# Rework of the last block's second matmul, its PSUM evacuation and the final output stores

A Trainium2 kernel in raw Bass, reviewed for correctness before it was run.

## The reference

~~~python
import numpy as np
import jax
import jax.numpy as jnp
def _softmax(x, axis=-1):
    return jax.nn.softmax(x, axis=axis)
def _gelu(x):
    return jax.nn.gelu(x, approximate=True)
def _silu(x):
    return jax.nn.silu(x)
def _sigmoid(x):
    return jax.nn.sigmoid(x)
def _layernorm(x, axis=-1, eps=1e-05):
    m = jnp.mean(x, axis=axis, keepdims=True)
    v = jnp.var(x, axis=axis, keepdims=True)
    return (x - m) / jnp.sqrt(v + eps)
def _scatter_add(tgt, idx, src, axis=0):
    return tgt.at[idx].add(src)
def _segment_sum(src, seg, n):
    return jax.ops.segment_sum(src, seg, n)
kernel_name = 'mk_adaln_ffn_d1_seqx_r4_23ee62'
def setup_inputs(seed: int=0):
    np.random.seed(seed)
    _w = jnp.asarray
    def _rec_inputs():
        import jax
        import jax.numpy as jnp
        _rk = jax.random.key(seed)
        x = -0.0003929 + 0.9999 * jax.random.normal(jax.random.fold_in(_rk, 1), (2, 1024, 256), jnp.float32)
        _lenS = 1024 - jax.random.randint(jax.random.fold_in(_rk, 7), (2,), 0, max(1, 1024 // 4) + 1, jnp.int32)
        _lenS2 = 1024 - jax.random.randint(jax.random.fold_in(_rk, 8), (2,), 0, max(1, 1024 // 4) + 1, jnp.int32)
        cond_256 = -0.0209273 + 1.04763 * jax.random.normal(jax.random.fold_in(_rk, 11), (2, 64), jnp.float32)
        return (x, cond_256)
    x, cond_256 = _rec_inputs()
    def _L0_cond_setup():
        import jax, jax.numpy as jnp
        import numpy as np
        EPS = 1e-08
        def hamilton(q1, q2):
            w1, x1, y1, z1 = (q1[..., i, :] for i in range(4))
            w2, x2, y2, z2 = (q2[..., i, :] for i in range(4))
            w = w1 * w2 - x1 * x2 - y1 * y2 - z1 * z2
            x = w1 * x2 + x1 * w2 + y1 * z2 - z1 * y2
            y = w1 * y2 - x1 * z2 + y1 * w2 + z1 * x2
            z = w1 * z2 + x1 * y2 - y1 * x2 + z1 * w2
            return jnp.stack([w, x, y, z], axis=-2)
        def _normalize(q):
            return q / jnp.sqrt(jnp.sum(q * q, axis=0, keepdims=True) + EPS)
        key = jax.random.key(seed)
        k1, k2, k3, k4 = jax.random.split(key, 4)
        B, T, d_model = (4, 1024, 256)
        quat_dim = d_model // 4
        x = jax.random.normal(k1, (B, T, d_model), dtype=jnp.float32)
        q_left = jax.random.normal(k2, (4, quat_dim), dtype=jnp.float32)
        q_right = jax.random.normal(k3, (4, quat_dim), dtype=jnp.float32)
        spectral_gate = jax.random.uniform(k4, (1, 1, 1, quat_dim), dtype=jnp.float32)
        return {'x': x, 'q_left': q_left, 'q_right': q_right, 'spectral_gate': spectral_gate}
    _L0_cond_all = _L0_cond_setup()
    _L0_cond_in = {k: v for k, v in _L0_cond_all.items() if k in ('q_right', 'spectral_gate')}
    del _L0_cond_all
    def _L0_ffn_setup():
        import jax, jax.numpy as jnp
        import numpy as np
        E = 8
        key = jax.random.key(seed)
        k0, k1, k2, k3 = jax.random.split(key, 4)
        B, S, H, F = (4, 1024, 256, 1024)
        x = jax.random.normal(k0, (B, S, H), jnp.float32)
        Wr = jax.random.normal(k1, (E, H), jnp.float32) * 0.02
        W1 = jax.random.normal(k2, (E, H, F), jnp.float32) * 0.02
        b1 = jnp.zeros((E, F), jnp.float32)
        W2 = jax.random.normal(k3, (E, F, H), jnp.float32) * 0.02
        b2 = jnp.zeros((E, H), jnp.float32)
        return {'x': x, 'Wr': Wr, 'W1': W1, 'b1': b1, 'W2': W2, 'b2': b2}
    _L0_ffn_all = _L0_ffn_setup()
    _L0_ffn_in = {k: v for k, v in _L0_ffn_all.items() if k in ('Wr', 'W1', 'b1', 'W2', 'b2')}
    del _L0_ffn_all
    return {'x': x, 'cond_256': cond_256, 'L0_cond_q_right': _L0_cond_in['q_right'], 'L0_cond_spectral_gate': _L0_cond_in['spectral_gate'], 'L0_ffn_Wr': _L0_ffn_in['Wr'], 'L0_ffn_W1': _L0_ffn_in['W1'], 'L0_ffn_b1': _L0_ffn_in['b1'], 'L0_ffn_W2': _L0_ffn_in['W2'], 'L0_ffn_b2': _L0_ffn_in['b2']}
def reference(x, cond_256, L0_cond_q_right, L0_cond_spectral_gate, L0_ffn_Wr, L0_ffn_W1, L0_ffn_b1, L0_ffn_W2, L0_ffn_b2):
    import jax
    import jax.numpy as jnp
    def _L0_cond_ref(x, q_left, q_right, spectral_gate):
        import jax, jax.numpy as jnp
        import numpy as np
        EPS = 1e-08
        def hamilton(q1, q2):
            w1, x1, y1, z1 = (q1[..., i, :] for i in range(4))
            w2, x2, y2, z2 = (q2[..., i, :] for i in range(4))
            w = w1 * w2 - x1 * x2 - y1 * y2 - z1 * z2
            x = w1 * x2 + x1 * w2 + y1 * z2 - z1 * y2
            y = w1 * y2 - x1 * z2 + y1 * w2 + z1 * x2
            z = w1 * z2 + x1 * y2 - y1 * x2 + z1 * w2
            return jnp.stack([w, x, y, z], axis=-2)
        def _normalize(q):
            return q / jnp.sqrt(jnp.sum(q * q, axis=0, keepdims=True) + EPS)
        B, T, d_model = x.shape
        quat_dim = d_model // 4
        x_quat = x.reshape(B, T, 4, quat_dim)
        x_spectral = jnp.fft.fft(x_quat, axis=1)
        x_filtered = jnp.fft.ifft(x_spectral * spectral_gate, axis=1).real.astype(x.dtype)
        q_left_n = _normalize(q_left)
        q_right_n = _normalize(q_right)
        conj_sign = jnp.array([1.0, -1.0, -1.0, -1.0], dtype=x.dtype)[:, None]
        q_right_conj = q_right_n * conj_sign
        x_right = hamilton(x_filtered, q_right_conj)
        x_rotated = hamilton(q_left_n, x_right)
        return x_rotated.reshape(B, T, d_model)
    def _L0_ffn_ref(x, Wr, W1, b1, W2, b2):
        import jax, jax.numpy as jnp
        import numpy as np
        E = 8
        B, S, H = x.shape
        xf = x.reshape(-1, H)
        probs = jax.nn.softmax(xf @ Wr.T, axis=-1)
        eid = E - 1
        h = jax.nn.gelu(xf @ W1[eid] + b1[eid], approximate=False)
        y = (h @ W2[eid] + b2[eid]) * probs[:, eid:eid + 1]
        return y.reshape(B, S, H)
    x = x + _L0_ffn_ref(_L0_cond_ref(x, cond_256, L0_cond_q_right, L0_cond_spectral_gate), L0_ffn_Wr, L0_ffn_W1, L0_ffn_b1, L0_ffn_W2, L0_ffn_b2)
    return x
_drawn_inputs = setup_inputs
def setup_inputs(seed=0):
    import zlib
    import numpy as np
    out = dict(_drawn_inputs(seed))
    spreads = {'L0_ffn_b1': (0.0, 0.8), 'L0_ffn_b2': (0.0, 0.613)}
    factors = {'cond_256': 4.916,
     'L0_cond_q_right': 4.464,
     'L0_cond_spectral_gate': 7.619,
     'L0_ffn_Wr': 8.0,
     'L0_ffn_W1': 4.579,
     'L0_ffn_W2': 4.243}
    for name, (base, spread) in spreads.items():
        noise = np.random.default_rng([zlib.crc32(name.encode()), seed]).standard_normal(out[name].shape)
        drawn = base * np.exp(spread * noise) if base else spread * noise
        out[name] = jnp.asarray(drawn.astype(out[name].dtype))
    for name, factor in factors.items():
        out[name] = (out[name] * factor).astype(out[name].dtype)
    return out
~~~

## The kernel before

This version passed the check below.

~~~python
from contextlib import ExitStack
import numpy as np
import concourse.bass as bass
from concourse import mybir
F32 = mybir.dt.float32
F32R = mybir.dt.float32r
ALU = mybir.AluOpType
ACT = mybir.ActivationFunctionType
AX = mybir.AxisListType
P = 128
EPS = 1e-8
def rotation_terms():
    w, x, y, z = range(4)
    B = [[(w, 1), (x, 1), (y, 1), (z, 1)],
         [(x, -1), (w, 1), (z, -1), (y, 1)],
         [(y, -1), (z, 1), (w, 1), (x, -1)],
         [(z, -1), (y, -1), (x, 1), (w, 1)]]
    J = [[0, -1, -1, -1], [1, 0, -1, 1], [1, 1, 0, -1], [1, -1, 1, 0]]
    component = np.zeros((4, 4, 4), int)
    sign = np.zeros((4, 4, 4), np.float32)
    for o in range(4):
        for c in range(4):
            terms = [B[o][c]] + [(B[k][c][0], J[o][k] * B[k][c][1]) for k in range(4) if k != o]
            for t, (q, s) in enumerate(terms):
                component[o, c, t], sign[o, c, t] = q, s
    return component, sign
def adaln_ffn(nc, x, small, W1_first, W1_rest, W2, b2, out):
    n_batch, n_seq, C = x.shape
    F = W1_first.shape[2] + W1_rest.shape[2]
    LANES = C // 4
    BLOCK = 512
    N_BLOCKS = n_batch * n_seq // BLOCK
    LAST = N_BLOCKS - 1
    TT = BLOCK // P
    SQ = 32
    QUADS = P // SQ
    KC = C // P
    FT = F // P
    SLOTS = 4
    LAG = 2
    N_QUAT = 4 + 16 + 1
    NE = (small.shape[1] - KC * N_QUAT - 16 - FT) // KC
    WARM_UP = 7
    CHUNK = 2 * P
    N_CHUNKS = F // CHUNK
    W2_TILES = 2
    assert C == KC * P == CHUNK and KC == 2 and FT == 2 * N_CHUNKS and N_CHUNKS == 4
    x_blocks = x.rearrange("a (b p j) c -> (a b) p j c", p=P, j=TT)
    x_squares = x.rearrange("a (b t n) (q c) -> (a b) q t n c", t=SQ, n=QUADS * TT, q=QUADS)
    out_blocks = out.rearrange("a (b p j) c -> (a b) p j c", p=P, j=TT)
    with ExitStack() as ctx:
        def sb(name, shape, dt=F32):
            return ctx.enter_context(nc.sbuf_tensor(name, shape, dt))
        def sem(name):
            return ctx.enter_context(nc.semaphore(name))
        ident = sb("ident", [P, P])
        lane_eye = sb("lane_eye", [P, SQ])
        AT_SIGNS = KC * N_QUAT
        AT_ROUTER = AT_SIGNS + 16
        AT_B1 = AT_ROUTER + KC * NE
        quats = sb("quats", [P, AT_B1 + FT])
        lane_quats = quats[:, 0:AT_SIGNS].rearrange("p (k n) -> p k n", k=KC)
        left_terms = lane_quats[:, :, 0:4]
        right_terms = lane_quats[:, :, 4:20]
        gate = lane_quats[:, :, 20:21]
        signs = quats[:, AT_SIGNS:AT_ROUTER]
        wr_cols = quats[:, AT_ROUTER:AT_B1].rearrange("p (k e) -> p k e", k=KC)
        b1_cols = quats[:, AT_B1:]
        squares = sb("squares", [P, KC, 2 + 1 + 4 + 1])
        norms = sb("norms", [P, 2, KC])
        inv_norms = sb("inv_norms", [P, 2, KC])
        minus_half = sb("minus_half", [P, 2, KC])
        signed = sb("signed", [P, KC, 16])
        terms = sb("terms", [P, KC * 4, 4])
        M = sb("M", [P, KC, 4])
        gated = sb("gated", [P, KC, 4])
        R_raw = sb("R_raw", [P, KC * 4, SQ])
        inv_both = sb("inv_both", [P, KC])
        R = sb("R", [P, KC * 4, SQ])
        w1_raw = sb("w1_raw", [P, KC, F])
        b2_all = sb("b2_all", [P, C])
        w2 = sb("w2", [P, FT, C])
        w1_hi = sb("w1_hi", [P, KC, F], F32R)
        w1_lo = sb("w1_lo", [P, KC, F], F32R)
        wr_wide = sb("wr_wide", [P, KC, SQ])
        w2_parts = sb("w2_parts", [P, FT, 2, C], F32R)
        x_in = sb("x_in", [P, TT, C])
        x_sq = sb("x_sq", [P, QUADS * TT, LANES])
        xT = sb("xT", [P, KC, BLOCK])
        xT_hi = [sb(f"xT_hi{i}", [P, KC, BLOCK], F32R) for i in range(2)]
        xT_lo = [sb(f"xT_lo{i}", [P, KC, BLOCK], F32R) for i in range(2)]
        h_all = sb("h_all", [P, SLOTS, BLOCK])
        h_hi = sb("h_hi", [P, SLOTS, BLOCK], F32R)
        h_lo = sb("h_lo", [P, SLOTS, BLOCK], F32R)
        logits_wide = sb("logits_wide", [P, TT, SQ])
        logits = logits_wide[:, :, 0:NE]
        logit_max = sb("logit_max", [P, TT])
        shifted = sb("shifted", [P, TT, NE])
        e_const = sb("e_const", [P, 1])
        exps = sb("exps", [P, TT, NE])
        exp_sum = sb("exp_sum", [P, TT])
        inv_sum = sb("inv_sum", [P, TT])
        prob = sb("prob", [P, TT])
        rest = sb("rest", [P, TT, C])
        part = sb("part", [P, TT, C])
        y = sb("y", [P, TT, C])
        warm = sb("warm", [P, P])
        gelu_scratch = sb("gelu_scratch", [P, 1])
        acc = [ctx.enter_context(nc.psum_tensor(f"acc{j}", [P, 512], F32)) for j in range(TT)]
        acc_high = [bank[:, 0:C] for bank in acc]
        acc_low = [bank[:, C:2 * C] for bank in acc]
        pre = [ctx.enter_context(nc.psum_tensor(f"pre{i}", [P, 512], F32)) for i in range(2)]
        lT_bank = ctx.enter_context(nc.psum_tensor("lT_bank", [P, 512], F32))
        extra = ctx.enter_context(nc.psum_tensor("extra", [P, 512], F32))
        logitsT = lT_bank[:, 0:P].rearrange("p (j t) -> p j t", j=TT)
        HALF = BLOCK // 2
        xT_ps = [bank[:, :].rearrange("p (k t) -> p k t", k=KC) for bank in acc[2:]]
        wr_ps = extra[:, 0:KC * NE].rearrange("p (k e) -> p k e", k=KC)
        first_fold_banks = [bank[:, 0:CHUNK] for bank in acc[:KC]]
        fold_banks = [None] + [bank[:, :].rearrange("p (k f) -> p k f", k=KC) for bank in (lT_bank, extra, acc[3])]
        q_loaded = sem("q_loaded")
        first_x_loaded = [sem(f"first_x_loaded{i}") for i in range(2)]
        w1_loaded = [sem(f"w1_loaded{i}") for i in range(2)]
        w2_loaded = [sem(f"w2_loaded{i}") for i in range(FT // W2_TILES)]
        b2_loaded = sem("b2_loaded")
        x_loaded = sem("x_loaded")
        x_sq_loaded = sem("x_sq_loaded")
        stored = sem("stored")
        warm_zeroed = sem("warm_zeroed")
        zeroed = sem("zeroed")
        ident_ready = sem("ident_ready")
        consts_ready = sem("consts_ready")
        wr_padded = sem("wr_padded")
        step = sem("step")
        norms_ready = sem("norms_ready")
        inv_norms_ready = sem("inv_norms_ready")
        R_raw_ready = sem("R_raw_ready")
        R_ready = sem("R_ready")
        folded = sem("folded")
        wr_folded = sem("wr_folded")
        wr_ready = sem("wr_ready")
        xT_copied = sem("xT_copied")
        w1_first_hi_ready = sem("w1_first_hi_ready")
        w1_first_lo_ready = sem("w1_first_lo_ready")
        w1_hi_ready = sem("w1_hi_ready")
        w1_lo_ready = sem("w1_lo_ready")
        w2_hi_ready = sem("w2_hi_ready")
        w2_lo_ready = sem("w2_lo_ready")
        first_x_turned = sem("first_x_turned")
        x_turned = sem("x_turned")
        xT_hi_ready = sem("xT_hi_ready")
        xT_lo_ready = sem("xT_lo_ready")
        logitsT_done = sem("logitsT_done")
        logits_turned = sem("logits_turned")
        max_ready = sem("max_ready")
        shifted_ready = sem("shifted_ready")
        exps_ready = sem("exps_ready")
        sum_ready = sem("sum_ready")
        inv_sum_ready = sem("inv_sum_ready")
        prob_ready = sem("prob_ready")
        rest_ready = sem("rest_ready")
        pre_done = sem("pre_done")
        h_hi_ready = sem("h_hi_ready")
        h_ready = sem("h_ready")
        h_lo_ready = sem("h_lo_ready")
        acc_done = sem("acc_done")
        tile_done = sem("tile_done")
        part_ready = sem("part_ready")
        y_ready = sem("y_ready")
        block = ctx.enter_context(nc.Block())
        def chunk(i):
            return slice(i * CHUNK, (i + 1) * CHUNK)
        def store(engine, j):
            engine.wait_ge(y_ready, TT * LAST + j + 1)
            engine.dma_start(out_blocks[LAST, :, j, :], y[:, j, :]).then_inc(stored, 16)
        @block.sync
        def _(sp):
            sp.dma_start(w1_raw[:, :, chunk(0)], W1_first).then_inc(w1_loaded[0], 16)
            for i in range(2):
                tiles = slice(i * TT // 2, (i + 1) * TT // 2)
                sp.dma_start(x_in[:, tiles, :], x_blocks[0, :, tiles, :]).then_inc(first_x_loaded[i], 16)
            sp.dma_start(w1_raw[:, :, CHUNK:], W1_rest).then_inc(w1_loaded[1], 16)
            for i in range(FT // W2_TILES):
                tiles = slice(i * W2_TILES, (i + 1) * W2_TILES)
                sp.dma_start(w2[:, tiles, :], W2[i]).then_inc(w2_loaded[i], 16)
            def load_squares(b):
                for q in range(QUADS):
                    sp.dma_start(x_sq[q * SQ:(q + 1) * SQ, :, :], x_squares[b, q]).then_inc(x_sq_loaded, 16)
            load_squares(1)
            sp.dma_start(b2_all[:, :], b2.to_broadcast([P, C])).then_inc(b2_loaded, 16)
            for b in range(N_BLOCKS):
                if b > 0:
                    sp.wait_ge(y_ready, TT * b)
                    sp.dma_start(out_blocks[b - 1], y[:, :, :]).then_inc(stored, 16)
                if b + 2 < N_BLOCKS:
                    sp.wait_ge(x_turned, KC * (b + 1))
                    load_squares(b + 2)
                if b < LAST:
                    sp.wait_ge(rest_ready, TT * (b + 1))
                    sp.dma_start(x_in[:, :, :], x_blocks[b + 1]).then_inc(x_loaded, 16)
            for j in range(0, TT, 2):
                store(sp, j)
            sp.wait_ge(stored, 16 * (LAST + TT))
        @block.gpsimd
        def _(pool):
            nc.gpsimd.memset(ident[:, :], 0.0).then_inc(zeroed, 1)
            pool.wait_ge(zeroed, 1)
            nc.gpsimd.affine_select(out=ident[:, :], in_=ident[:, :], compare_op=ALU.not_equal, fill=1.0,
                                    base=0, pattern=[[-1, P]], channel_multiplier=1).then_inc(ident_ready, 1)
            nc.gpsimd.memset(minus_half[:, :, :], -0.5).then_inc(consts_ready, 1)
            nc.gpsimd.memset(e_const[:, :], float(np.e)).then_inc(consts_ready, 1)
            nc.gpsimd.memset(wr_wide[:, :, :], 0.0).then_inc(wr_padded, 1)
            pool.wait_ge(consts_ready, 2)
            pool.wait_ge(norms_ready, 2)
            nc.gpsimd.tensor_tensor(inv_norms[:, :, :], norms[:, :, :], minus_half[:, :, :],
                                    ALU.pow).then_inc(inv_norms_ready, 1)
            for b in range(N_BLOCKS):
                pool.wait_ge(max_ready, b + 1)
                nc.gpsimd.tensor_tensor(shifted[:, :, :], logits,
                                        logit_max[:, :].unsqueeze(2).to_broadcast([P, TT, NE]),
                                        ALU.subtract).then_inc(shifted_ready, 1)
                pool.wait_ge(shifted_ready, b + 1)
                nc.gpsimd.tensor_tensor(exps[:, :, :], e_const[:, :].unsqueeze(2).to_broadcast([P, TT, NE]),
                                        shifted[:, :, :], ALU.pow).then_inc(exps_ready, 1)
        @block.scalar
        def _(act):
            act.dma_start(quats[:, :], small).then_inc(q_loaded, 16)
            act.wait_ge(warm_zeroed, 1)
            nc.scalar.activation(gelu_scratch[:, :], warm[:, 0:1], ACT.Gelu)
            def split_x(b, k):
                act.wait_ge(x_turned, KC * (b - 1) + k + 1)
                nc.scalar.activation(xT_hi[b % 2][:, k, :], xT[:, k, :], ACT.Copy).then_inc(xT_hi_ready, 1)
            def split_first_x(half):
                act.wait_ge(first_x_turned, half + 1)
                nc.scalar.activation(xT_hi[0][:, :, half * HALF:(half + 1) * HALF], xT_ps[half],
                                     ACT.Copy).then_inc(xT_hi_ready, 1)
            def split_w1(i):
                act.wait_ge(folded, KC * (i + 1))
                nc.scalar.activation(w1_hi[:, :, chunk(i)], fold_banks[i], ACT.Copy).then_inc(w1_hi_ready, 1)
            def take_router():
                act.wait_ge(wr_folded, 1)
                act.wait_ge(wr_padded, 1)
                nc.scalar.activation(wr_wide[:, :, 0:NE], wr_ps, ACT.Copy).then_inc(wr_ready, 1)
            def copy_first_x(half):
                act.wait_ge(xT_lo_ready, half + 1)
                nc.scalar.activation(xT[:, :, half * HALF:(half + 1) * HALF], xT_ps[half],
                                     ACT.Copy).then_inc(xT_copied, 1)
            def gelu(b, f):
                act.wait_ge(pre_done, FT * b + f + 1)
                if f >= SLOTS:
                    act.wait_ge(acc_done, (FT - 1) * b + f + 1 - SLOTS)
                elif b > 0 and f == SLOTS - 1:
                    act.wait_ge(tile_done, TT * b)
                elif b > 0:
                    act.wait_ge(acc_done, (FT - 1) * (b - 1) + FT + f + 1 - SLOTS)
                s = f % SLOTS
                nc.scalar.activation(h_hi[:, s, :], pre[f % 2][:, :], ACT.Gelu,
                                     bias=b1_cols[:, f:f + 1]).then_inc(h_hi_ready, 1)
                if b == 0 and f == 0:
                    split_w1(1)
                nc.scalar.activation(h_all[:, s, :], pre[f % 2][:, :], ACT.Gelu,
                                     bias=b1_cols[:, f:f + 1]).then_inc(h_ready, 1)
            for half in range(2):
                split_first_x(half)
            take_router()
            for half in range(2):
                copy_first_x(half)
            for b in range(N_BLOCKS):
                for f in range(FT):
                    gelu(b, f)
                    if b == 0 and f == 0:
                        split_w1(2)
                        split_w1(3)
                    if f == 4 and b < LAST:
                        for k in range(KC):
                            split_x(b + 1, k)
            for j in range(1, TT, 2):
                store(act, j)
        @block.vector
        def _(dve):
            nc.vector.memset(warm[:, :], 0.0).then_inc(warm_zeroed, 1)
            nc.vector.memset(squares[:, :, :], EPS).then_inc(step, 1)
            dve.wait_ge(ident_ready, 1)
            nc.vector.tensor_reduce(lane_eye[:, :], ident[:, :].rearrange("p (o l) -> p l o", l=SQ),
                                    AX.X, ALU.add).then_inc(step, 1)
            dve.wait_ge(q_loaded, 16)
            dve.wait_ge(step, 2)
            nc.vector.tensor_tensor(squares[:, :, 0:2], left_terms[:, :, 0:2], left_terms[:, :, 0:2],
                                    ALU.mult).then_inc(step, 1)
            nc.vector.tensor_tensor(squares[:, :, 3:7], right_terms[:, :, ::4], right_terms[:, :, ::4],
                                    ALU.mult).then_inc(step, 1)
            nc.vector.tensor_tensor(signed[:, :, :], right_terms, signs.unsqueeze(1).to_broadcast([P, KC, 16]),
                                    ALU.mult).then_inc(step, 1)
            dve.wait_ge(step, 4)
            nc.vector.tensor_reduce(norms[:, 0, :], squares[:, :, 0:3], AX.X, ALU.add).then_inc(norms_ready, 1)
            nc.vector.tensor_reduce(norms[:, 1, :], squares[:, :, 3:8], AX.X, ALU.add).then_inc(norms_ready, 1)
            dve.wait_ge(step, 5)
            for k in range(KC):
                nc.vector.tensor_tensor(terms[:, 4 * k:4 * k + 4, :],
                                        signed[:, k, :].rearrange("p (c t) -> p c t", t=4),
                                        left_terms[:, k, :].unsqueeze(1).to_broadcast([P, 4, 4]),
                                        ALU.mult).then_inc(step, 1)
            dve.wait_ge(step, 7)
            nc.vector.tensor_reduce(M[:, :, :].rearrange("p k c -> p (k c)"), terms[:, :, :],
                                    AX.X, ALU.add).then_inc(step, 1)
            dve.wait_ge(step, 8)
            nc.vector.tensor_tensor(gated[:, :, :], M[:, :, :], gate.to_broadcast([P, KC, 4]),
                                    ALU.mult).then_inc(step, 1)
            dve.wait_ge(step, 9)
            nc.vector.tensor_tensor(R_raw[:, :, :], lane_eye[:, :].unsqueeze(1).to_broadcast([P, KC * 4, SQ]),
                                    gated[:, :, :].rearrange("p k c -> p (k c)").unsqueeze(2)
                                    .to_broadcast([P, KC * 4, SQ]), ALU.mult).then_inc(R_raw_ready, 1)
            dve.wait_ge(inv_norms_ready, 1)
            nc.vector.tensor_tensor(inv_both[:, :], inv_norms[:, 0, :], inv_norms[:, 1, :],
                                    ALU.mult).then_inc(step, 1)
            dve.wait_ge(R_raw_ready, 1)
            dve.wait_ge(step, 10)
            for k in range(KC):
                mine = slice(4 * k, 4 * k + 4)
                nc.vector.tensor_scalar(R[:, mine, :], R_raw[:, mine, :], inv_both[:, k:k + 1], None,
                                        ALU.mult).then_inc(R_ready, 1)
            def split_x(b, k):
                dve.wait_ge(xT_hi_ready, KC * b + k + 1)
                nc.vector.tensor_tensor(xT_lo[b % 2][:, k, :], xT[:, k, :],
                                        xT_hi[b % 2][:, k, :].bitcast(F32), ALU.subtract).then_inc(xT_lo_ready, 1)
            def split_first_x(half):
                tokens = slice(half * HALF, (half + 1) * HALF)
                dve.wait_ge(xT_hi_ready, half + 1)
                nc.vector.tensor_tensor(xT_lo[0][:, :, tokens], xT_ps[half], xT_hi[0][:, :, tokens].bitcast(F32),
                                        ALU.subtract).then_inc(xT_lo_ready, 1)
            def first_w1_high(k):
                dve.wait_ge(folded, k + 1)
                nc.vector.tensor_scalar(w1_hi[:, k, chunk(0)], first_fold_banks[k], inv_both[:, k:k + 1], None,
                                        ALU.mult).then_inc(w1_first_hi_ready, 1)
            def first_w1_low(k):
                dve.wait_ge(w1_first_hi_ready, k + 1)
                nc.vector.scalar_tensor_tensor(
                    out=w1_lo[:, k, chunk(0)], in0=first_fold_banks[k], scalar=inv_both[:, k:k + 1],
                    in1=w1_hi[:, k, chunk(0)].bitcast(F32), op0=ALU.mult,
                    op1=ALU.subtract).then_inc(w1_first_lo_ready, 1)
            def split_w1(i):
                dve.wait_ge(w1_hi_ready, i)
                nc.vector.tensor_tensor(w1_lo[:, :, chunk(i)], fold_banks[i], w1_hi[:, :, chunk(i)].bitcast(F32),
                                        ALU.subtract).then_inc(w1_lo_ready, 1)
            def split_w2(i):
                tiles = slice(i * W2_TILES, (i + 1) * W2_TILES)
                dve.wait_ge(w2_loaded[i], 16)
                nc.vector.tensor_copy(w2_parts[:, tiles, 0, :], w2[:, tiles, :]).then_inc(w2_hi_ready, 1)
                dve.wait_ge(w2_hi_ready, i + 1)
                nc.vector.tensor_tensor(w2_parts[:, tiles, 1, :], w2[:, tiles, :],
                                        w2_parts[:, tiles, 0, :].bitcast(F32), ALU.subtract).then_inc(w2_lo_ready, 1)
            def turn_x(b):
                dve.wait_ge(x_sq_loaded, 16 * QUADS * b)
                for k in range(KC):
                    nc.vector.transpose(xT[:, k, :].rearrange("p (j t s) -> p j s t", j=TT, s=QUADS),
                                        x_sq[:, :, k::KC].rearrange("p (s j) c -> p j s c", j=TT)
                                        ).then_inc(x_turned, 1)
            def low_hidden(b, f):
                s = f % SLOTS
                dve.wait_ge(h_ready, FT * b + f + 1)
                nc.vector.tensor_tensor(h_lo[:, s, :], h_all[:, s, :], h_hi[:, s, :].bitcast(F32),
                                        ALU.subtract).then_inc(h_lo_ready, 1)
            def logits_of(b):
                dve.wait_ge(logitsT_done, b + 1)
                for s in range(QUADS):
                    rows = slice(s * SQ, (s + 1) * SQ)
                    nc.vector.transpose(logits_wide[rows, :, :], logitsT[rows, :, :]).then_inc(logits_turned, 1)
                dve.wait_ge(logits_turned, QUADS * (b + 1))
                nc.vector.tensor_reduce(logit_max[:, :], logits, AX.X, ALU.max).then_inc(max_ready, 1)
            def probability(b):
                dve.wait_ge(exps_ready, b + 1)
                nc.vector.tensor_reduce(exp_sum[:, :], exps[:, :, :], AX.X, ALU.add).then_inc(sum_ready, 1)
                dve.wait_ge(sum_ready, b + 1)
                nc.vector.reciprocal(inv_sum[:, :], exp_sum[:, :]).then_inc(inv_sum_ready, 1)
                dve.wait_ge(inv_sum_ready, b + 1)
                nc.vector.tensor_tensor(prob[:, :], exps[:, :, NE - 1], inv_sum[:, :], ALU.mult).then_inc(prob_ready, 1)
                dve.wait_ge(prob_ready, b + 1)
            def bias_and_x(b, j):
                if b == 0:
                    dve.wait_ge(b2_loaded, 16)
                    dve.wait_ge(first_x_loaded[j * 2 // TT], 16)
                else:
                    dve.wait_ge(x_loaded, 16 * b)
                nc.vector.scalar_tensor_tensor(
                    out=rest[:, j, :], in0=b2_all[:, :], scalar=prob[:, j:j + 1], in1=x_in[:, j, :],
                    op0=ALU.mult, op1=ALU.add).then_inc(rest_ready, 1)
            def finish(b):
                if b > 0:
                    dve.wait_ge(stored, 16 * b)
                dve.wait_ge(rest_ready, TT * (b + 1))
                for j in range(TT):
                    dve.wait_ge(tile_done, TT * b + j + 1)
                    more = rest
                    if b < LAST:
                        nc.vector.scalar_tensor_tensor(
                            out=part[:, j, :], in0=acc_low[j], scalar=prob[:, j:j + 1], in1=rest[:, j, :],
                            op0=ALU.mult, op1=ALU.add).then_inc(part_ready, 1)
                        dve.wait_ge(part_ready, TT * b + j + 1)
                        more = part
                    nc.vector.scalar_tensor_tensor(
                        out=y[:, j, :], in0=acc_high[j], scalar=prob[:, j:j + 1], in1=more[:, j, :],
                        op0=ALU.mult, op1=ALU.add).then_inc(y_ready, 1)
            for k in range(KC):
                first_w1_high(k)
            for k in range(KC):
                first_w1_low(k)
            for half in range(2):
                split_first_x(half)
            split_w2(0)
            split_w1(1)
            for b in range(N_BLOCKS):
                if b > 0:
                    finish(b - 1)
                low_hidden(b, 0)
                if b == 0:
                    split_w1(2)
                    split_w1(3)
                    low_hidden(b, 1)
                    split_w2(1)
                    logits_of(b)
                else:
                    logits_of(b)
                    low_hidden(b, 1)
                low_hidden(b, 2)
                if b == 0:
                    split_w2(2)
                    low_hidden(b, 3)
                if b < LAST:
                    turn_x(b + 1)
                if b == 0:
                    split_w2(3)
                else:
                    low_hidden(b, 3)
                low_hidden(b, 4)
                if b < LAST:
                    for k in range(KC):
                        split_x(b + 1, k)
                probability(b)
                bias_and_x(b, 0)
                bias_and_x(b, 1)
                low_hidden(b, 5)
                bias_and_x(b, 2)
                bias_and_x(b, 3)
                low_hidden(b, 6)
                low_hidden(b, 7)
            finish(LAST)
        @block.tensor
        def _(pe):
            pe.wait_ge(warm_zeroed, 1)
            for _ in range(WARM_UP):
                nc.tensor.matmul(lT_bank[:, 0:P], warm[:, :], warm[:, :], start=True, stop=True)
            def fold(i):
                pe.wait_ge(w1_loaded[min(i, 1)], 16)
                if i == 2:
                    pe.wait_ge(wr_ready, 1)
                elif i == 3:
                    pe.wait_ge(xT_lo_ready, 2)
                    pe.wait_ge(xT_copied, 2)
                for k in range(KC):
                    nc.tensor.matmul(first_fold_banks[k] if i == 0 else fold_banks[i][:, k, :],
                                     (R_raw if i == 0 else R)[:, 4 * k:4 * k + 4, :], w1_raw[:, k, chunk(i)],
                                     start=True, stop=True).then_inc(folded, 1)
            def fold_router():
                pe.wait_ge(R_ready, KC)
                for k in range(KC):
                    last = nc.tensor.matmul(wr_ps[:, k, :], R[:, 4 * k:4 * k + 4, :], wr_cols[:, k, :],
                                            start=True, stop=True)
                last.then_inc(wr_folded, 1)
            def router(b):
                if b == 0:
                    pe.wait_ge(wr_ready, 1)
                    pe.wait_ge(xT_copied, 2)
                    pe.wait_ge(w1_lo_ready, 1)
                else:
                    pe.wait_ge(logits_turned, QUADS * b)
                    pe.wait_ge(x_turned, KC * b)
                tokens = xT[:, :, :].rearrange("p k (j s t) -> p k s j t", j=TT, s=QUADS)
                for k in range(KC):
                    for s in range(QUADS):
                        last = nc.tensor.matmul(lT_bank[s * SQ:(s + 1) * SQ, 0:P], wr_wide[:, k, :],
                                                tokens[:, k, s, :, :], start=(k == 0), stop=(k == KC - 1),
                                                tile_position=(0, s * SQ))
                last.then_inc(logitsT_done, 1)
            def opening():
                def products(w, part_of_x, half, f, ends=False):
                    tokens = slice(half * HALF, (half + 1) * HALF)
                    for k in range(KC):
                        last = nc.tensor.matmul(pre[f][:, tokens], w[:, k, f * P:(f + 1) * P], part_of_x[0][:, k, tokens],
                                                start=(w is w1_hi and part_of_x is xT_hi and half == 0 and k == 0),
                                                stop=(ends and k == KC - 1), skip_group_check=True)
                    return last
                pe.wait_ge(w1_first_hi_ready, KC)
                for half in range(2):
                    pe.wait_ge(xT_hi_ready, half + 1)
                    for f in range(2):
                        products(w1_hi, xT_hi, half, f)
                    if half == 0:
                        pe.wait_ge(w1_first_lo_ready, KC)
                    for f in range(2):
                        products(w1_lo, xT_hi, half, f)
                for f in range(2):
                    for half in range(2):
                        pe.wait_ge(xT_lo_ready, half + 1)
                        last = products(w1_hi, xT_lo, half, f, ends=True)
                    last.then_inc(pre_done, 1)
            def first_product(b, f):
                if b == 0 and f % 2 == 0:
                    pe.wait_ge(w1_lo_ready, f // 2)
                pe.wait_ge(h_ready, FT * b + f - 1)
                bank = pre[f % 2]
                cols = slice(f * P, (f + 1) * P)
                hi, lo = xT_hi[b % 2], xT_lo[b % 2]
                steps = [(w1_hi, hi, 0), (w1_hi, lo, 0), (w1_hi, hi, 1), (w1_hi, lo, 1), (w1_lo, hi, 0), (w1_lo, hi, 1)]
                for n, (w, part_of_x, k) in enumerate(steps):
                    last = nc.tensor.matmul(bank[:, :], w[:, k, cols], part_of_x[:, k, :],
                                            start=(n == 0), stop=(n == len(steps) - 1))
                last.then_inc(pre_done, 1)
            def high(b, f, j):
                rows = h_hi[:, f % SLOTS, j * P:(j + 1) * P]
                if b < LAST:
                    nc.tensor.matmul(acc[j][:, :], rows, w2_parts[:, f, :, :], start=(f == 0), stop=False)
                else:
                    nc.tensor.matmul(acc_high[j], rows, w2_parts[:, f, 0, :], start=(f == 0), stop=False)
                    nc.tensor.matmul(acc_high[j], rows, w2_parts[:, f, 1, :], start=False, stop=False)
            def low(b, f, j):
                return nc.tensor.matmul(acc_high[j], h_lo[:, f % SLOTS, j * P:(j + 1) * P], w2_parts[:, f, 0, :],
                                        start=False, stop=(f == FT - 1))
            def second_product(b, f):
                if b == 0 and f % W2_TILES == 0:
                    pe.wait_ge(w2_lo_ready, f // W2_TILES + 1)
                pe.wait_ge(h_hi_ready, FT * b + f + 1)
                if f == FT - 1:
                    pe.wait_ge(h_lo_ready, FT * b + f + 1)
                    for j in range(TT):
                        high(b, f, j)
                        low(b, f, j).then_inc(tile_done, 1)
                    return
                for j in range(TT):
                    if f == 0 and b == 0 and j == 3:
                        pe.wait_ge(w1_lo_ready, 3)
                    if f == 0 and b > 0:
                        pe.wait_ge(y_ready, TT * (b - 1) + j + 1)
                    high(b, f, j)
                pe.wait_ge(h_lo_ready, FT * b + f + 1)
                for j in range(TT):
                    last = low(b, f, j)
                last.then_inc(acc_done, 1)
            pe.wait_ge(R_raw_ready, 1)
            fold(0)
            pe.wait_ge(ident_ready, 1)
            channels = x_in[:, :, :].rearrange("p j (m k) -> p j k m", k=KC)
            for half in range(2):
                pe.wait_ge(first_x_loaded[half], 16)
                for k in range(KC):
                    for j in range(TT // 2):
                        last = nc.tensor.transpose(xT_ps[half][:, k, j * P:(j + 1) * P],
                                                   channels[:, half * TT // 2 + j, k], ident[:, :])
                last.then_inc(first_x_turned, 1)
            fold_router()
            opening()
            for i in range(1, N_CHUNKS):
                fold(i)
            for b in range(N_BLOCKS):
                for f in range(FT):
                    if b > 0 or f > 1:
                        first_product(b, f)
                    if b == 0 and f == LAG:
                        router(0)
                    if b > 0 and f == 0:
                        second_product(b - 1, FT - 1)
                    if f >= LAG:
                        second_product(b, f - LAG)
                second_product(b, FT - 2)
                if b < LAST:
                    router(b + 1)
            second_product(LAST, FT - 1)
def kernel(**inputs):
    import concourse.bacc as _bacc
    from concourse.bass_utils import run_bass_kernel_spmd as _run
    q_right = np.asarray(inputs["L0_cond_q_right"])
    n_quat, lanes = q_right.shape
    n_experts, hidden = inputs["L0_ffn_b1"].shape
    component, sign = rotation_terms()
    by_lane = [np.reshape(a, (-1, lanes // 2, 2)) for a in
               (inputs["cond_256"], q_right, inputs["L0_cond_spectral_gate"])]
    left, right, gate = [a.transpose(1, 2, 0) for a in by_lane]
    quat_rows = np.concatenate([np.concatenate(
        [left[:, :, [0, 1, 1, 1]], right[:, :, component[o].reshape(16)], gate], axis=2) for o in range(n_quat)])
    sign_rows = np.repeat(sign.reshape(n_quat, 16), lanes // 2, axis=0)
    router = np.reshape(np.transpose(inputs["L0_ffn_Wr"]), (P, -1))
    b1 = np.reshape(inputs["L0_ffn_b1"][n_experts - 1], (-1, P)).T
    W1 = np.reshape(inputs["L0_ffn_W1"][n_experts - 1], (P, 2, hidden))
    W2 = np.reshape(inputs["L0_ffn_W2"][n_experts - 1], (-1, 2, P, W1.shape[0] * 2)).transpose(0, 2, 1, 3)
    arrays = {
        "x": inputs["x"],
        "small": np.concatenate([quat_rows.reshape(P, -1), sign_rows, router, b1], axis=1),
        "W1_first": W1[:, :, :2 * P],
        "W1_rest": W1[:, :, 2 * P:],
        "W2": W2,
        "b2": inputs["L0_ffn_b2"][n_experts - 1:],
    }
    arrays = {name: np.ascontiguousarray(a) for name, a in arrays.items()}
    nc = _bacc.Bacc("TRN2", target_bir_lowering=False, num_devices=1)
    args = [nc.dram_tensor(f"in_{name}", a.shape, mybir.dt.from_np(a.dtype), kind="ExternalInput").ap()
            for name, a in arrays.items()]
    out = nc.dram_tensor("out", arrays["x"].shape, F32, kind="ExternalOutput").ap()
    adaln_ffn(nc, *args, out)
    r = _run(nc, [{f"in_{name}": a for name, a in arrays.items()}], core_ids=[0])
    return r.results[0]["out"]
~~~

## The change

In the last block, hidden tiles 0 to 4 use the 512-column matmul that forms the high and low W2 products together. Tiles 5 to 7 add both products straight into the high half of each accumulator. The low half can then be folded into `part` early, while the PE is still busy, so only one vector instruction per token tile is left at the end. The last token tile is finished in two column halves, each with its own add and store, to shorten the kernel's tail.

~~~diff
--- before.py
+++ after.py
@@ -37,8 +37,9 @@
     KC = C // P
     FT = F // P
     SLOTS = 4
     LAG = 2
+    SINGLE = 5
     N_QUAT = 4 + 16 + 1
     NE = (small.shape[1] - KC * N_QUAT - 16 - FT) // KC
     WARM_UP = 7
     CHUNK = 2 * P
@@ -169,11 +170,11 @@
         y_ready = sem("y_ready")
         block = ctx.enter_context(nc.Block())
         def chunk(i):
             return slice(i * CHUNK, (i + 1) * CHUNK)
-        def store(engine, j):
-            engine.wait_ge(y_ready, TT * LAST + j + 1)
-            engine.dma_start(out_blocks[LAST, :, j, :], y[:, j, :]).then_inc(stored, 16)
+        def store(engine, j, n, cols=slice(0, C)):
+            engine.wait_ge(y_ready, TT * LAST + n)
+            engine.dma_start(out_blocks[LAST, :, j, cols], y[:, j, cols]).then_inc(stored, 16)
         @block.sync
         def _(sp):
             sp.dma_start(w1_raw[:, :, chunk(0)], W1_first).then_inc(w1_loaded[0], 16)
             for i in range(2):
@@ -197,11 +198,12 @@
                     load_squares(b + 2)
                 if b < LAST:
                     sp.wait_ge(rest_ready, TT * (b + 1))
                     sp.dma_start(x_in[:, :, :], x_blocks[b + 1]).then_inc(x_loaded, 16)
-            for j in range(0, TT, 2):
-                store(sp, j)
-            sp.wait_ge(stored, 16 * (LAST + TT))
+            store(sp, 0, 1)
+            store(sp, 2, 3)
+            store(sp, 3, 5, slice(C // 2, C))
+            sp.wait_ge(stored, 16 * (LAST + TT + 1))
         @block.gpsimd
         def _(pool):
             nc.gpsimd.memset(ident[:, :], 0.0).then_inc(zeroed, 1)
             pool.wait_ge(zeroed, 1)
@@ -273,10 +275,10 @@
                         split_w1(3)
                     if f == 4 and b < LAST:
                         for k in range(KC):
                             split_x(b + 1, k)
-            for j in range(1, TT, 2):
-                store(act, j)
+            store(act, 1, 2)
+            store(act, 3, 4, slice(0, C // 2))
         @block.vector
         def _(dve):
             nc.vector.memset(warm[:, :], 0.0).then_inc(warm_zeroed, 1)
             nc.vector.memset(squares[:, :, :], EPS).then_inc(step, 1)
@@ -383,24 +385,39 @@
                     dve.wait_ge(x_loaded, 16 * b)
                 nc.vector.scalar_tensor_tensor(
                     out=rest[:, j, :], in0=b2_all[:, :], scalar=prob[:, j:j + 1], in1=x_in[:, j, :],
                     op0=ALU.mult, op1=ALU.add).then_inc(rest_ready, 1)
+            def add_low(b, j):
+                nc.vector.scalar_tensor_tensor(
+                    out=part[:, j, :], in0=acc_low[j], scalar=prob[:, j:j + 1], in1=rest[:, j, :],
+                    op0=ALU.mult, op1=ALU.add).then_inc(part_ready, 1)
+            def add_high(j, cols=slice(0, C)):
+                nc.vector.scalar_tensor_tensor(
+                    out=y[:, j, cols], in0=acc_high[j][:, cols], scalar=prob[:, j:j + 1], in1=part[:, j, cols],
+                    op0=ALU.mult, op1=ALU.add).then_inc(y_ready, 1)
             def finish(b):
                 if b > 0:
                     dve.wait_ge(stored, 16 * b)
                 dve.wait_ge(rest_ready, TT * (b + 1))
                 for j in range(TT):
                     dve.wait_ge(tile_done, TT * b + j + 1)
-                    more = rest
-                    if b < LAST:
-                        nc.vector.scalar_tensor_tensor(
-                            out=part[:, j, :], in0=acc_low[j], scalar=prob[:, j:j + 1], in1=rest[:, j, :],
-                            op0=ALU.mult, op1=ALU.add).then_inc(part_ready, 1)
-                        dve.wait_ge(part_ready, TT * b + j + 1)
-                        more = part
-                    nc.vector.scalar_tensor_tensor(
-                        out=y[:, j, :], in0=acc_high[j], scalar=prob[:, j:j + 1], in1=more[:, j, :],
-                        op0=ALU.mult, op1=ALU.add).then_inc(y_ready, 1)
+                    add_low(b, j)
+                    dve.wait_ge(part_ready, TT * b + j + 1)
+                    add_high(j)
+            def last_lows():
+                dve.wait_ge(acc_done, (FT - 1) * LAST + SINGLE)
+                dve.wait_ge(rest_ready, TT * N_BLOCKS)
+                for j in range(TT):
+                    add_low(LAST, j)
+            def finish_last():
+                dve.wait_ge(stored, 16 * LAST)
+                dve.wait_ge(part_ready, TT * N_BLOCKS)
+                for j in range(TT - 1):
+                    dve.wait_ge(tile_done, TT * LAST + j + 1)
+                    add_high(j)
+                for half in range(2):
+                    dve.wait_ge(tile_done, TT * LAST + TT + half)
+                    add_high(TT - 1, slice(half * C // 2, (half + 1) * C // 2))
             for k in range(KC):
                 first_w1_high(k)
             for k in range(KC):
                 first_w1_low(k)
@@ -440,11 +457,13 @@
                 bias_and_x(b, 1)
                 low_hidden(b, 5)
                 bias_and_x(b, 2)
                 bias_and_x(b, 3)
+                if b == LAST:
+                    last_lows()
                 low_hidden(b, 6)
                 low_hidden(b, 7)
-            finish(LAST)
+            finish_last()
         @block.tensor
         def _(pe):
             pe.wait_ge(warm_zeroed, 1)
             for _ in range(WARM_UP):
@@ -516,16 +535,30 @@
                                             start=(n == 0), stop=(n == len(steps) - 1))
                 last.then_inc(pre_done, 1)
             def high(b, f, j):
                 rows = h_hi[:, f % SLOTS, j * P:(j + 1) * P]
-                if b < LAST:
+                if b < LAST or f < SINGLE:
                     nc.tensor.matmul(acc[j][:, :], rows, w2_parts[:, f, :, :], start=(f == 0), stop=False)
                 else:
-                    nc.tensor.matmul(acc_high[j], rows, w2_parts[:, f, 0, :], start=(f == 0), stop=False)
-                    nc.tensor.matmul(acc_high[j], rows, w2_parts[:, f, 1, :], start=False, stop=False)
+                    nc.tensor.matmul(acc_high[j], rows, w2_parts[:, f, 0, :], start=False, stop=False,
+                                     skip_group_check=True)
+                    nc.tensor.matmul(acc_high[j], rows, w2_parts[:, f, 1, :], start=False, stop=False,
+                                     skip_group_check=True)
             def low(b, f, j):
                 return nc.tensor.matmul(acc_high[j], h_lo[:, f % SLOTS, j * P:(j + 1) * P], w2_parts[:, f, 0, :],
-                                        start=False, stop=(f == FT - 1))
+                                        start=False, stop=(f == FT - 1 or (b == LAST and f == SINGLE - 1)),
+                                        skip_group_check=(b == LAST and f >= SINGLE))
+            def last_half(half):
+                f, j = FT - 1, TT - 1
+                cols = slice(half * C // 2, (half + 1) * C // 2)
+                hi = h_hi[:, f % SLOTS, j * P:(j + 1) * P]
+                lo = h_lo[:, f % SLOTS, j * P:(j + 1) * P]
+                nc.tensor.matmul(acc[j][:, cols], hi, w2_parts[:, f, 0, cols], start=False, stop=False,
+                                 skip_group_check=True)
+                nc.tensor.matmul(acc[j][:, cols], hi, w2_parts[:, f, 1, cols], start=False, stop=False,
+                                 skip_group_check=True)
+                nc.tensor.matmul(acc[j][:, cols], lo, w2_parts[:, f, 0, cols], start=False, stop=True,
+                                 skip_group_check=True).then_inc(tile_done, 1)
             def second_product(b, f):
                 if b == 0 and f % W2_TILES == 0:
                     pe.wait_ge(w2_lo_ready, f // W2_TILES + 1)
                 pe.wait_ge(h_hi_ready, FT * b + f + 1)
@@ -539,13 +572,31 @@
                     if f == 0 and b == 0 and j == 3:
                         pe.wait_ge(w1_lo_ready, 3)
                     if f == 0 and b > 0:
                         pe.wait_ge(y_ready, TT * (b - 1) + j + 1)
+                    if b == LAST and f == SINGLE:
+                        pe.wait_ge(part_ready, TT * LAST + j + 1)
                     high(b, f, j)
                 pe.wait_ge(h_lo_ready, FT * b + f + 1)
                 for j in range(TT):
                     last = low(b, f, j)
                 last.then_inc(acc_done, 1)
+            def last_two():
+                f = FT - 1
+                pe.wait_ge(h_lo_ready, FT * LAST + f)
+                for j in range(TT - 1):
+                    high(LAST, f - 1, j)
+                    low(LAST, f - 1, j)
+                pe.wait_ge(h_lo_ready, FT * LAST + f + 1)
+                high(LAST, f, 0)
+                low(LAST, f, 0).then_inc(tile_done, 1)
+                high(LAST, f - 1, TT - 1)
+                low(LAST, f - 1, TT - 1)
+                for j in range(1, TT - 1):
+                    high(LAST, f, j)
+                    low(LAST, f, j).then_inc(tile_done, 1)
+                for half in range(2):
+                    last_half(half)
             pe.wait_ge(R_raw_ready, 1)
             fold(0)
             pe.wait_ge(ident_ready, 1)
             channels = x_in[:, :, :].rearrange("p j (m k) -> p j k m", k=KC)
@@ -567,14 +618,18 @@
                     if b == 0 and f == LAG:
                         router(0)
                     if b > 0 and f == 0:
                         second_product(b - 1, FT - 1)
-                    if f >= LAG:
+                    if f >= LAG and (b < LAST or f < SINGLE):
                         second_product(b, f - LAG)
-                second_product(b, FT - 2)
+                    elif b == LAST and f == SINGLE:
+                        for g in range(f - LAG, SINGLE):
+                            second_product(b, g)
                 if b < LAST:
+                    second_product(b, FT - 2)
                     router(b + 1)
-            second_product(LAST, FT - 1)
+            second_product(LAST, SINGLE)
+            last_two()
 def kernel(**inputs):
     import concourse.bacc as _bacc
     from concourse.bass_utils import run_bass_kernel_spmd as _run
     q_right = np.asarray(inputs["L0_cond_q_right"])
~~~

## The check

The check is the build for the chip, then a run in the instruction-level simulator with its race detector on. The run must end, and the outputs must be finite and agree with the reference within bounds. The ways it can end:

A. it passes
B. a data race: two accesses to the same memory (SBUF, PSUM or DRAM) that nothing orders, a PSUM bank conflict among them
C. a semaphore race: a wait that different increments can meet, or an increment or clear that is not ordered with a wait and can change what the wait sees
D. deadlock or hang: instructions wait on each other for ever, whether the build finds the cycle, the simulator stops, or the run times out
E. NaN or inf turns up in an output or on the way
F. wrong values: finite, but they differ from the reference by more than the check allows
G. a read of memory that was never written or still holds another tile's data, or an access out of bounds
H. the build refuses the kernel: no space, an operand or instruction that the hardware rules do not allow, or a check of the builder such as low-precision accumulation
I. the chip stops the program with an error

## The review, before the run

Constants: N_BLOCKS=4, LAST=3, TT=4, FT=8, SLOTS=4, SINGLE=5, C=256. Each `acc[j]` is one 2 KiB bank, with `acc_high` in columns 0:256 and `acc_low` in columns 256:512.

**Semaphore counts**
- `acc_done` gains 7 per block, so it enters block 3 at 21. Products 0 to 4 take it to 26, which is what `(FT - 1) * LAST + SINGLE` waits for. `gelu(3, 7)` needs 25, given by product 3. Safe.
- `part_ready` is 12 after block 2. `last_lows` takes it to 16, and the PE waits for 13 to 16 by bank. Safe.
- `tile_done` ends at 17: three full tiles and two halves. `finish_last` waits for 13, 14, 15, 16 and 17. `gelu` never asks for more than 12. Safe.
- `y_ready` ends at 17. The stores wait for 13, 15 and 17 on SP, and for 14 and 16 on ACT. Safe.
- `stored` counts 3 block stores and 5 tail stores, 128 in all, which equals `16 * (LAST + TT + 1)`. Safe.

**Deadlock**
- `first_product(3, 6)` and `first_product(3, 7)` need `h_ready` 29 and 30. Those need `acc_done` 22 and 23, already reached at trips 2 and 3.
- On DVE, `last_lows` follows `low_hidden(3, 5)` and needs product 4. Product 4 needs only `h_lo_ready` 29, produced earlier. No cycle.

**Buffers**
- `part` is rewritten in `last_lows` after `acc_done` 26. That lies behind the PE's `y_ready` waits up to 12, so block 2's reads are over.
- `y` is rewritten after `stored` reaches 48.
- In `last_two` the PE reads `h_hi` having waited only on `h_lo_ready`. DVE raised that after waiting on `h_ready`, which ACT raises after writing `h_hi`. Ordered.
- Slot 3 of the hidden buffers is reused after product 3. Safe.
- The two half-row stores of tile 3 touch disjoint columns in SBUF and DRAM.

**Values**
- `low(3, 4, j)` carries `stop=True`, and later matmuls use `start=False` with `skip_group_check=True`. Stop does not clear written-bits, so they accumulate.
- Tile 3 receives f=6 inside `last_two` and f=7 in two halves. Every (f, j) pair is added once, and the low products of f=0..4 arrive through `part`. Values are right.

**PSUM banks**
- `last_lows` reads columns 256:512 of bank j, and `high(3, 5, j)` writes columns 0:256 of the same bank. `pe.wait_ge(part_ready, TT * LAST + j + 1)` orders them. The bytes are disjoint, so this wait exists only for the bank.
- The old code keeps the same discipline. `copy_first_x` waits on `xT_lo_ready` so that ACT and DVE do not read one bank together. `first_fold_banks` uses two banks where one would hold the data.
- For tiles 0 to 2 in `last_two`, DVE reads bank j while the PE is in another bank. Safe.

**Least trusted place: `last_half`.** Both halves write `acc[j][:, cols]` with j=3, so both are in bank 3, on all 128 partitions. Half 0 ends with `.then_inc(tile_done, 1)`, raising the count to 16. The PE then goes directly into half 1's three matmuls on columns 128:256, with no wait between them.

DVE passes `dve.wait_ge(tile_done, TT * LAST + TT + half)` at 16 and runs `add_high(TT - 1, ...)`, which reads columns 0:128 of bank 3. Nothing orders that read against half 1's writes. The bytes differ but the bank and quadrants are the same.

The Trainium skill's PSUM page counts a TensorE write beside a VectorE read in one bank and quadrant as a collision, even at disjoint columns. DVE may be delayed by `add_high(2)`, but that is timing, not order.

It would pass only if the detector compares bytes alone or judges by simulated time. Closing the hole needs either a second bank for half 1 or a wait for 17 before the first half's read.

Chances: A 20%, B 71%, C 1%, D 2%, E 1%, F 2%, G 1%, H 2%, I 0%.

Forecast: B

## The result

The version failed with a data race.

~~~text
PsumBankConflict: PSUM bank conflict (core 0): DVE READ(acc3) and the earlier PE WRITE(acc3) both use PSUM bank 3, partitions 0-31, and nothing orders them: the earlier instruction is PE instruction #532 and engine DVE is only synchronized with PE instructions through #529. Two engines may not access one 2048-byte PSUM bank within the same 32-partition quadrant at the same time, reads included and whether or not their bytes overlap (here partitions 0-127 on PE and 0-127 on DVE): the bank is one single-ported RAM per partition and the hardware does not arbitrate. On trn2 the NEFF runs to completion and NRT reports TRAINIUM_NC_ERROR_TYPE_PSUM_COLLISION (NRT_EXEC_COMPLETED_WITH_ERR, code 1004), a colliding read can return corrupted data and a colliding Activation or DVE write is mostly dropped; measured for every pairing of a PE write, an Activation read or write and a DVE read or write in one block, clean across quadrants and across banks. Order the two with a semaphore wait, or put them on different banks. (neuron-cc's scheduler fences such pairs, in a pass concourse does not run; Tile serializes the accesses to each PSUM bank.)
Prior Instruction I-1275 :  PE Matmult out=[dt.float32@acc3_set+128:[[512, 128], [1, 128]]] in=[dt.float32r@w2_parts_set+3712:[[4096, 128], [1, 128]], dt.float32r@h_lo_set+1920:[[2048, 128], [1, 128]]] start_tensor_calc=False stop_tensor_calc=True tile_size=(128, 128) tile_position=(0, 0)  update:S[tile_done]++1
Current Instruction I-593 : DVE TensorScalarPtr wait:S[tile_done]>=16 out=[dt.float32@y_set+768:[[1024, 128], [1, 128]]] in=[dt.float32@acc3_set:[[512, 128], [1, 128]], dt.float32@prob_set+3:[[4, 128], [1, 1]], dt.float32@part_set+768:[[1024, 128], [1, 128]]] op0=AluOpType.mult reverse0=False op1=AluOpType.add reverse1=False apply_transpose=False is_tensor_scalar_addr=False is_scalar_tensor_tensor=True is_tensor_tensor_scan=False negate_second_output=False  update:S[y_ready]++1
~~~

## The repair

A later version passed the same check. Against the failing version:

~~~diff
--- before.py
+++ after.py
@@ -171,9 +171,9 @@
         block = ctx.enter_context(nc.Block())
         def chunk(i):
             return slice(i * CHUNK, (i + 1) * CHUNK)
-        def store(engine, j, n, cols=slice(0, C)):
-            engine.wait_ge(y_ready, TT * LAST + n)
-            engine.dma_start(out_blocks[LAST, :, j, cols], y[:, j, cols]).then_inc(stored, 16)
+        def store(engine, j):
+            engine.wait_ge(y_ready, TT * LAST + j + 1)
+            engine.dma_start(out_blocks[LAST, :, j, :], y[:, j, :]).then_inc(stored, 16)
         @block.sync
         def _(sp):
             sp.dma_start(w1_raw[:, :, chunk(0)], W1_first).then_inc(w1_loaded[0], 16)
@@ -199,10 +199,9 @@
                 if b < LAST:
                     sp.wait_ge(rest_ready, TT * (b + 1))
                     sp.dma_start(x_in[:, :, :], x_blocks[b + 1]).then_inc(x_loaded, 16)
-            store(sp, 0, 1)
-            store(sp, 2, 3)
-            store(sp, 3, 5, slice(C // 2, C))
-            sp.wait_ge(stored, 16 * (LAST + TT + 1))
+            for j in range(0, TT, 2):
+                store(sp, j)
+            sp.wait_ge(stored, 16 * (LAST + TT))
         @block.gpsimd
         def _(pool):
             nc.gpsimd.memset(ident[:, :], 0.0).then_inc(zeroed, 1)
@@ -276,8 +275,8 @@
                     if f == 4 and b < LAST:
                         for k in range(KC):
                             split_x(b + 1, k)
-            store(act, 1, 2)
-            store(act, 3, 4, slice(0, C // 2))
+            for j in range(1, TT, 2):
+                store(act, j)
         @block.vector
         def _(dve):
             nc.vector.memset(warm[:, :], 0.0).then_inc(warm_zeroed, 1)
@@ -390,9 +389,9 @@
                 nc.vector.scalar_tensor_tensor(
                     out=part[:, j, :], in0=acc_low[j], scalar=prob[:, j:j + 1], in1=rest[:, j, :],
                     op0=ALU.mult, op1=ALU.add).then_inc(part_ready, 1)
-            def add_high(j, cols=slice(0, C)):
+            def add_high(j):
                 nc.vector.scalar_tensor_tensor(
-                    out=y[:, j, cols], in0=acc_high[j][:, cols], scalar=prob[:, j:j + 1], in1=part[:, j, cols],
+                    out=y[:, j, :], in0=acc_high[j], scalar=prob[:, j:j + 1], in1=part[:, j, :],
                     op0=ALU.mult, op1=ALU.add).then_inc(y_ready, 1)
             def finish(b):
                 if b > 0:
@@ -411,12 +410,9 @@
             def finish_last():
                 dve.wait_ge(stored, 16 * LAST)
                 dve.wait_ge(part_ready, TT * N_BLOCKS)
-                for j in range(TT - 1):
+                for j in range(TT):
                     dve.wait_ge(tile_done, TT * LAST + j + 1)
                     add_high(j)
-                for half in range(2):
-                    dve.wait_ge(tile_done, TT * LAST + TT + half)
-                    add_high(TT - 1, slice(half * C // 2, (half + 1) * C // 2))
             for k in range(KC):
                 first_w1_high(k)
             for k in range(KC):
@@ -547,17 +543,6 @@
                 return nc.tensor.matmul(acc_high[j], h_lo[:, f % SLOTS, j * P:(j + 1) * P], w2_parts[:, f, 0, :],
                                         start=False, stop=(f == FT - 1 or (b == LAST and f == SINGLE - 1)),
                                         skip_group_check=(b == LAST and f >= SINGLE))
-            def last_half(half):
-                f, j = FT - 1, TT - 1
-                cols = slice(half * C // 2, (half + 1) * C // 2)
-                hi = h_hi[:, f % SLOTS, j * P:(j + 1) * P]
-                lo = h_lo[:, f % SLOTS, j * P:(j + 1) * P]
-                nc.tensor.matmul(acc[j][:, cols], hi, w2_parts[:, f, 0, cols], start=False, stop=False,
-                                 skip_group_check=True)
-                nc.tensor.matmul(acc[j][:, cols], hi, w2_parts[:, f, 1, cols], start=False, stop=False,
-                                 skip_group_check=True)
-                nc.tensor.matmul(acc[j][:, cols], lo, w2_parts[:, f, 0, cols], start=False, stop=True,
-                                 skip_group_check=True).then_inc(tile_done, 1)
             def second_product(b, f):
                 if b == 0 and f % W2_TILES == 0:
                     pe.wait_ge(w2_lo_ready, f // W2_TILES + 1)
@@ -591,11 +576,9 @@
                 low(LAST, f, 0).then_inc(tile_done, 1)
                 high(LAST, f - 1, TT - 1)
                 low(LAST, f - 1, TT - 1)
-                for j in range(1, TT - 1):
+                for j in range(1, TT):
                     high(LAST, f, j)
                     low(LAST, f, j).then_inc(tile_done, 1)
-                for half in range(2):
-                    last_half(half)
             pe.wait_ge(R_raw_ready, 1)
             fold(0)
             pe.wait_ge(ident_ready, 1)
~~~

## Which parts matter

Each of these was run through the same check:

- only the part of the repair at lines 414 to 419 (from `for j in range(TT - 1):`) of the failing version: failed with a data race, as before
- only the part of the repair at lines 550 to 598 (from `def last_half(half):`) of the failing version: deadlocked ("DeadlockException: Deadlock detected! / simulate(): machine quiescent with 6 timeline(s) still parked — deadlock: /   core 0 I-1276: parked on DeviceAcquire { device: Engine { engine: DVE, component: WAIT_STAGE }, role: OTHER, parts: DeviceParts { mask: 65535, mode: 0 } }")
- the repair without its part at lines 393 to 395 (from `def add_high(j, cols=slice(0, C)):`) of the failing version: passed the check
- the repair without its part at lines 550 to 598 (from `def last_half(half):`) of the failing version: failed with a data race, as before

## Why

The fault is in the last token tile of the last block. `last_half` splits that tile into two column halves with `cols = slice(half * C // 2, (half + 1) * C // 2)`. Both halves write `acc[j][:, cols]` with j=3, so both lie in PSUM bank 3. Half 0 ends with `.then_inc(tile_done, 1)` on its third matmul, and the PE then runs half 1's three matmuls with no wait in between.

`tile_done` stands at 12 after three blocks. Tiles 0 to 2 raise it to 15, half 0 to 16 and half 1 to 17. In `finish_last`, `dve.wait_ge(tile_done, TT * LAST + TT + half)` asks for 16 before the first half is read. The value 16 says that half 0 is finished and says nothing about half 1.

The message fits this count. The DVE instruction has `wait:S[tile_done]>=16`, reads `acc3_set` from column 0 and writes `y_set+768`, which is 3 * 256: tile 3, first half. The PE instruction writes `acc3_set+128` with `stop_tensor_calc=True` and updates `tile_done`. Its `w2_parts_set+3712` is 7 * 512 + 128, and its `h_lo_set+1920` is 3 * 512 + 3 * 128. It is therefore half 1's third matmul, for f=7 and j=3. DVE is synchronized through #529 and the conflict is with #532. The distance of three is half 1's three matmuls.

The bytes are disjoint: columns 0:128 against 128:256. The checker judges by bank and 32-partition quadrant. It also judges by order rather than time, since the message says that "nothing orders them" and that DVE "is only synchronized with PE instructions through #529".

The part at lines 550 to 598 removes the cause. It drops `last_half` and runs `for j in range(1, TT):` with `low(LAST, f, j).then_inc(tile_done, 1)`. The increment to 16 now sits on the last matmul that touches bank 3, so a wait for 16 orders every write before the read. This is a cure and does not merely quiet the checker. Its price is the overlap of the two halves at the tail. Without this part, the rest of the repair still failed with the data race.

The part at lines 414 to 419 makes DVE match. Alone it failed with the race, because DVE still reads bank 3 at 16 with nothing to order that read against half 1's writes, and the read now spans all 256 columns.

Applied alone, the PE part deadlocked. In code order, DVE waits for 16, adds the first half, then waits for 17. The PE's last increment in that variant is the fourth of the block, which gives 16, and the PE code ends there. No engine holds the seventeenth increment, so the wait is never met. The store `store(sp, 3, 5, slice(C // 2, C))` needs `y_ready` at 17, which the missing second add would have raised. The printed deadlock line names a DVE wait stage but no semaphore, so this account comes from counting.

The change to `add_high`'s signature has nothing to do with the fault: the repair without lines 393 to 395 passed.

The store edits were not run separately. By count they are needed once `y_ready` ends at 16 and five tail stores become four, but they do not touch the race. Two alternatives that keep the halves were not run: waiting for 17 before the first half's read, and giving half 1 another bank.

## On a chip

Yes, harm is possible whenever the first half's read overlaps half 1's matmuls. The Trainium skill's PSUM page reports that a TensorE write beside a VectorE read in one bank and quadrant raises PSUM_COLLISION even at disjoint columns, with the run ending in status 1004 and colliding reads mostly returning wrong data. Whether the two would overlap in this kernel's timing is not shown.

## The review in hindsight

The review chose the right letter and named the right place. The deciding step was to follow the PE past the increment: "The PE then goes directly into half 1's three matmuls on columns 128:256, with no wait between them." It then compared bank and quadrant instead of bytes, and refused to take the delay from `add_high(2)` as ordering. The message confirms each point, down to the DVE wait at 16 and the three unsynchronized PE instructions.

It left open whether the detector "compares bytes alone or judges by simulated time". The tool text settles both against passing.

One statement was too narrow: "Closing the hole needs either a second bank for half 1 or a wait for 17 before the first half's read." The repair that passed took a third way. It merged the halves, so that one increment follows the last write to the bank.

## What to carry to other kernels

When a PSUM tile is split so that one part can be read earlier, check whether the parts share a bank and a 32-partition quadrant; disjoint columns do not make the overlap legal. For each engine read of PSUM, list every matmul, and every access by another engine, that touches that bank and quadrant, not only the matmuls that wrote the bytes being read, and check that each is ordered either before the read, as by the awaited count, or after it, as `high(3, 5, j)` is through `part_ready`. When increments are merged or removed, recount every wait on that semaphore and on those raised behind it: here, changing only the PE side turned the race into a deadlock.
